# A change to a kernel

A Trainium2 kernel in raw Bass for eight cores. Each change is traced through the code before it is run; then its result is given, and at the end why.

## The inputs

From the reference program:

~~~python
kernel_name = 'mk_seq_postln_d1_jaxref_1024_cd908d'
def setup_inputs(seed: int = 0):
    np.random.seed(seed)
    _w = jnp.asarray
    def _L0_attn_setup():
        import jax, jax.numpy as jnp
        import numpy as np
        DIM = 1024
        NUM_HEADS = 16
        HEAD_DIM = DIM // NUM_HEADS
        WINDOW = 256
        SCALE = HEAD_DIM ** (-0.5)
        key = jax.random.key(seed)
        ks = jax.random.split(key, 5)
        B, L = (4, 4096)
        x = jax.random.normal(ks[0], (B, L, DIM), dtype=jnp.float32)
        q_w = jax.random.normal(ks[1], (DIM, DIM), dtype=jnp.float32) * DIM ** (-0.5)
        kv_w = jax.random.normal(ks[2], (2 * HEAD_DIM, DIM), dtype=jnp.float32) * DIM ** (-0.5)
        proj_w = jax.random.normal(ks[3], (DIM, DIM), dtype=jnp.float32) * DIM ** (-0.5)
        proj_b = jax.random.normal(ks[4], (DIM,), dtype=jnp.float32) * 0.01
        return {'x': x, 'q_w': q_w, 'kv_w': kv_w, 'proj_w': proj_w, 'proj_b': proj_b}
    _L0_attn_in = _L0_attn_setup()
    def _L0_ffn_setup():
        import jax, jax.numpy as jnp
        import numpy as np
        DIM = 1024
        HIDDEN = 3072
        SCALE = 1.0 / 127.0
        def _dequant(w_int, dtype):
            return w_int.astype(dtype) * jnp.asarray(SCALE, dtype)
        key = jax.random.key(seed)
        k_x, k_g, k_u, k_d = jax.random.split(key, 4)
        x = jax.random.normal(k_x, (4, 2048, DIM), dtype=jnp.float32)
        w_gate = jax.random.randint(k_g, (HIDDEN, DIM), -127, 128, dtype=jnp.int32)
        w_up = jax.random.randint(k_u, (HIDDEN, DIM), -127, 128, dtype=jnp.int32)
        w_down = jax.random.randint(k_d, (DIM, HIDDEN), -127, 128, dtype=jnp.int32)
        return {'x': x, 'w_gate': w_gate, 'w_up': w_up, 'w_down': w_down}
    _L0_ffn_in = _L0_ffn_setup()
    _d = {
        "L0_attn_x": _L0_attn_in["x"],
        "L0_attn_q_w": _L0_attn_in["q_w"],
        "L0_attn_kv_w": _L0_attn_in["kv_w"],
        "L0_attn_proj_w": _L0_attn_in["proj_w"],
        "L0_attn_proj_b": _L0_attn_in["proj_b"],
        "L0_ffn_w_gate": _L0_ffn_in["w_gate"],
        "L0_ffn_w_up": _L0_ffn_in["w_up"],
        "L0_ffn_w_down": _L0_ffn_in["w_down"],
    }
    _x0 = _d["L0_attn_x"]
    _d["L0_attn_x"] = jax.random.normal(jax.random.fold_in(jax.random.key(seed), 1), (1, 16384, 1024), dtype=_x0.dtype)
    del _x0
    return _d
~~~

## The kernel

This version passes the check below. Parts that the changes do not touch are left out, as marked.

~~~python
import numpy as np
from contextlib import ExitStack
import concourse.bass as bass
import concourse.mybir as mybir
from concourse.bass_utils import run_bass_kernel_spmd
F32 = mybir.dt.float32
BF16 = mybir.dt.bfloat16
I8 = mybir.dt.int8
AF = mybir.ActivationFunctionType
ALU = mybir.AluOpType
AX = mybir.AxisListType
NCORES = 8
DM = 1024
DC = 8
HID = 3072
HC = 24
NH = 16
HD = 64
WIN = 256
T = 2048
CT = 512
NCK = T // CT
NTC = CT // 128
NPAIR = 8
NWGU = 4
NRB = 4
NX2 = 6
NTB = 3
NE = 3
NSUB = 6
KSUB = HC // NSUB
NU = 16
QSCALE = 0.125
FS = 1.0 / 127.0
EPS = 1e-5
RN = 1.0 / DM
HW = [(h, wt) for h in range(2) for wt in range(2)]
def unit(u):
    c, i = divmod(u, NU)
    return i % NPAIR, 2 * c + i // NPAIR
def proj_rb(c, t):
    return t if c == 0 else t % 2
def down_rb(c, t):
    return 2 + t % 2
def x2_slot(c, t):
    return (4 * c + t) % NX2
def make_order():
    order = []
    late = []
    clock = [0]
    qn = [0]
    pairs = [0]
    def put(*step):
        order.append(step)
    def later(n, f):
        late.append((clock[0] + n, f))
    def tick(n=1):
        clock[0] += n
        now = [f for (at, f) in late if at <= clock[0]]
        late[:] = [(at, f) for (at, f) in late if at > clock[0]]
        for f in now:
            f()
    def flush():
        while late:
            tick()
    def q_bank():
        qn[0] += 1
        return 5 + qn[0] % 2
    def next_pair():
        pairs[0] += 1
        return 2 * (pairs[0] % 2)
    def kv(c):
        put("KV", c, q_bank())
        later(1, lambda: put("VT", c))
    def q(c, j):
        put("Q", c, j, q_bank())
    class Attn:
        def __init__(self, c, banks):
            self.u0, self.banks, self.k, self.due = NU * c, banks, 0, None
        def done(self):
            return self.k >= NU + 3
        def slot(self):
            k, u = self.k, self.u0 + self.k
            self.k += 1
            sb = self.banks[k % len(self.banks)]
            if 0 <= k - 2 < NU:
                put("AT", u - 2)
            if k < NU:
                put("S", u, sb)
            if 0 <= k - 3 < NU:
                put("AV", u - 3)
            if k < NU:
                put("softmax", u, sb)
            if 0 <= k - 1 < NU:
                self.due = u - 1
        def settle(self):
            if self.due is not None:
                put("norm", self.due)
                self.due = None
    def proj(c, t, d_out=3, d_tr=5):
        put("proj", c, t, next_pair())
        later(d_out, lambda: put("out1", c, t))
        later(d_tr, lambda: put("x2T", c, t))
    def gu(c, m):
        pb = next_pair()
        put("G", c, m, pb)
        yield
        put("U", c, m, pb)
        nxt = c * HC + m + NWGU - 1
        if c * HC + m > 0 and nxt < NCK * HC:
            put("wgu", nxt)
        yield
    def down(c, t):
        pb = next_pair()
        def fin():
            put("out2", c, t)
            put("store", c, t)
        for s in range(NSUB):
            put("down", c, t, pb, s)
            if s == NSUB - 1:
                later(2, fin)
            yield s
    for gm in range(NWGU):
        put("wgu", gm)
    put("wd", 0)
    put("wd", 1)
    for t in range(NTC):
        put("x0", 0, t)
    pro = []
    for c in range(NCK):
        pro.append(lambda c=c: kv(c))
        for j in range(NPAIR):
            pro.append(lambda c=c, j=j: q(c, j))
    att = Attn(0, (0, 2))
    n_hold = 5
    head, hold = pro[:-n_hold], pro[-n_hold:]
    started = 0
    nxt = 2.0
    for i, f in enumerate(head):
        f()
        tick()
        if i == 16:
            for t in range(NTC):
                put("bias", 0, t)
        while not att.done() and i >= nxt:
            att.slot()
            att.settle()
            nxt += 1.6
        if att.k >= 12 and started < 2 and i >= 20:
            proj(0, started)
            tick()
            started += 1
    while not att.done():
        att.slot()
        att.settle()
    while started < NTC:
        proj(0, started)
        tick()
        started += 1
    for f in hold:
        f()
        tick()
    flush()
    put("wd", 2)
    def chunk(c):
        for m in range(HC):
            yield from gu(c, m)
            if m in (8, 10):
                put("x0", c + 1, (m - 8) // 2)
            if m in (12, 14):
                put("bias", c + 1, (m - 12) // 2)
            if m in (17, 20):
                yield from project(c + 1, 0 if m == 17 else 1)
        for t in range(NTC):
            yield from down(c, t)
            if t < 2:
                yield from project(c + 1, t + 2)
    def project(c, t):
        put("proj", c, t, next_pair())
        yield
        later(3, lambda: put("out1", c, t))
        later(4, lambda: between.append(("x2T", c, t)))
        if t < 2:
            later(4, lambda: put("x0", c, t + 2))
            later(9, lambda: put("bias", c, t + 2))
        yield
    between = []
    for c in range(NCK - 1):
        att = Attn(c + 1, (5,))
        for beat, _ in enumerate(chunk(c)):
            if beat % 3 == 0 and not att.done():
                att.slot()
            elif between and beat % 3 == 1:
                put(*between.pop(0))
            tick()
            if beat % 3 == 1:
                att.settle()
        assert att.done()
        flush()
        while between:
            put(*between.pop(0))
    c = NCK - 1
    for m in range(HC):
        for _ in gu(c, m):
            tick()
    for t in range(NTC - 1):
        for _ in down(c, t):
            tick()
    pb = next_pair()
    for n in range(2):
        for s in range(NSUB):
            put("downh", c, NTC - 1, pb, n, s)
            tick()
# ... lines 214 to 217 left out
def psum_of(step):
    kind = step[0]
    if kind in ("KV", "Q"):
        return (step[-1],)
    if kind in ("S", "proj"):
        return (step[-1], step[-1] + 1)
    if kind in ("G", "U"):
# ... lines 225 to 229 left out
    if kind in ("VT", "AT", "x2T"):
        return (7,)
    return (4,) if kind == "AV" else ()
def bank_turns(order):
    turn, used = {}, [0] * 8
    for step in order:
        for b in psum_of(step):
            turn[use_of(step), b] = used[b]
            used[b] += 1
    return turn
def use_of(step):
    kind = step[0]
    if kind in ("KV", "VT", "S", "AT", "AV"):
        return (kind, step[1])
    if kind in ("Q", "proj", "x2T"):
        return (kind, step[1], step[2])
    if kind in ("G", "U"):
        return ("GU", step[1], step[2])
    return ("down", step[1], step[2])
def build_program():
    nc = bass.Bass("TRN2", target_bir_lowering=False)
    xtm_d = nc.dram_tensor("xtm", [T, DM], F32, kind="ExternalInput").ap()
    xfc_d = nc.dram_tensor("xfc", [NCK, 128, DC, CT], F32, kind="ExternalInput").ap()
    wq_d = nc.dram_tensor("wq", [NPAIR, 128, DC * 128], F32, kind="ExternalInput").ap()
    wkv_d = nc.dram_tensor("wkv", [128, DC * 128], F32, kind="ExternalInput").ap()
    wp_d = nc.dram_tensor("wp", [128, DC, DM], F32, kind="ExternalInput").ap()
    brep_d = nc.dram_tensor("brep", [128, DM], F32, kind="ExternalInput").ap()
    wgu_d = nc.dram_tensor("wgu", [HC, 128, 2, DC * 128], I8, kind="ExternalInput").ap()
    wd_d = nc.dram_tensor("wd", [128, HC, DM], I8, kind="ExternalInput").ap()
    y_d = nc.dram_tensor("y", [T, DM], F32, kind="ExternalOutput").ap()
    order = make_order()
# ... lines 261 to 263 left out
    qbank = {use_of(s): s[-1] for s in order if s[0] in ("KV", "Q")}
    LASTP = next(s[1] for s in order if s[0] == "lastout")
    LASTD = ("down", NCK - 1, NTC - 1)
    with ExitStack() as ctx:
        sb = lambda name, shape, dt: ctx.enter_context(nc.sbuf_tensor(name, shape, dt))
        sem = lambda name: ctx.enter_context(nc.semaphore(name))
# ... lines 270 to 275 left out
        kr_sb = sb("krep", [128, T], BF16)
# ... lines 277 to 287 left out
        rr_sb = sb("rr", [128, 4, 4], F32)
        ln_sb = sb("ln", [128, 4, 4], F32)
        lt_sb = sb("lt", [128, 12], F32)
        psall = ctx.enter_context(nc.psum_tensor("ps", [128, 8, 512], F32))
        H_v = H_sb[:, :].rearrange("p (m t) -> p m t", m=HC)
        wq_v = H_sb[:, 0:NPAIR * DC * 128].rearrange(
            "p (j k f) -> p j k f", j=NPAIR, k=DC)
        X2_v = H_sb[:, NPAIR * DC * 128:HC * CT].rearrange("p (k t) -> p k t", k=DC)
        X3_v = wd_sb[:, 20:24, :].rearrange("p a (k t) -> p (a k) t", t=CT)
        wkv_sb = x2s_sb[:, 4, :].rearrange("p (k f) -> p k f", k=DC)
        vtmp_sb = x2s_sb[:, 5, 0:CT]
        x2d_sb = QO_sb[:, 0, 0:DM]
        def xbuf(b):
            return X_sb[:, b, :, :] if b < 2 else (X2_v if b == 2 else X3_v)
        def bank(i):
            return psall[:, i, :]
        def bank2(i):
            return psall[:, i:i + 2, :]
        def bankB(i):
            return psall[:, i, :].bitcast(BF16)
        full = [sem(f"full{b}") for b in range(8)]
        free = [sem(f"free{b}") for b in range(8)]
        s_ident, s_consts, s_pool = sem("ident"), sem("consts"), sem("pool")
        s_vtmp, s_khi = sem("vtmp"), sem("khi")
        s_max, s_recip, s_norm = sem("rowmax"), sem("recip"), sem("norm")
        s_tanh = sem("tanh")
        s_sq, s_rstd, s_out = sem("sq"), sem("rstd"), sem("out")
        s_last = sem("lastv")
        s_lastc = sem("lastc")
        d_x = [[sem("x0a"), sem("x0b")], [sem("x1")], [sem("x2")], [sem("x3")]]
        d_wkv = sem("dwkv")
        d_wq = [sem(f"dwq{j}") for j in range(NPAIR)]
        d_wp = [sem(f"dwp{h}") for h in range(2)]
        d_wd = [sem(f"dwd{h}") for h in range(3)]
        d_wgu = [sem(f"dwgu{q}") for q in range(NWGU)]
        d_x0 = [sem(f"dx0{r}") for r in range(NRB)]
        d_bias = [sem(f"dbias{r}") for r in range(NRB)]
        d_st = [sem(f"dst{r}") for r in range(NRB)]
        d_last = [sem(f"dlast{n}") for n in range(2)]
        def got(use, b):
            return turn[use, b] + 1
        def x0_loads(c, t):
            return sum(1 for s in order[:order.index(("x0", c, t)) + 1]
                       if s[0] == "x0" and proj_rb(s[1], s[2]) == proj_rb(c, t))
        def stores(c, t):
            return sum(1 for s in order[:order.index(("store", c, t))]
                       if s[0] == "store" and down_rb(s[1], s[2]) == down_rb(c, t)) \
                if (c, t) != LASTD[1:] else \
                sum(1 for s in order if s[0] == "store" and down_rb(s[1], s[2]) == down_rb(c, t))
        x0_n = {(c, t): x0_loads(c, t) for c in range(NCK) for t in range(NTC)}
        st_n = {(c, t): stores(c, t) for c in range(NCK) for t in range(NTC)}
        ln_n = {}
        for s in order:
            if s[0] == "proj" or (s[0] == "down" and s[4] == NSUB - 1):
                ln_n["LN1" if s[0] == "proj" else "LN2", s[1], s[2]] = len(ln_n)
        out_n = {}
        for s in order:
            if s[0] in ("out1", "out2"):
                out_n["LN1" if s[0] == "out1" else "LN2", s[1], s[2]] = len(out_n) + 1
        CONSTS = [0.0, 1.0, -0.5]
        for i, cv in enumerate(CONSTS):
            nc.const_aps.register(F32, float(cv), cpool[:, i:i + 1])
        neghalf = cpool[:, 2:3]
        def tensor_program(t):
            def claim(use, b):
                if turn[use, b] > 0:
                    t.wait_ge(free[b], turn[use, b])
            def group(out, pieces, done=None, tpos=None):
                last = None
                for i, (lhs, rhs) in enumerate(pieces):
                    last = t.matmul(out, lhs, rhs, start=i == 0,
                                    stop=i == len(pieces) - 1, tile_position=tpos)
                if done is not None:
                    last.then_inc(done, 1)
            t.wait_ge(s_ident, 1)
            for _ in range(56):
                t.matmul(bank(0)[:, 0:128], identB[:, :], identB[:, :],
                         start=True, stop=True)
            x_seen = set()
            def wait_x(c, part):
                if (c, part) not in x_seen:
                    x_seen.add((c, part))
                    t.wait_ge(d_x[c][part], 16)
            for step in order:
                kind = step[0]
                if kind == "KV":
                    _, c, b = step
                    if c == 0:
                        t.wait_ge(d_wkv, 16)
                    claim(("KV", c), b)
                    for k in range(DC):
                        if k % 4 == 0:
                            wait_x(c, k // 4 if c == 0 else 0)
                        mm = t.matmul(bank(b)[:, 0:CT], wkv_sb[:, k, :], xbuf(c)[:, k, :],
                                      start=k == 0, stop=k == DC - 1)
                    mm.then_inc(full[b], 1)
                elif kind == "VT":
                    c = step[1]
                    claim(("VT", c), 7)
                    if c == 0:
                        t.wait_ge(s_ident, 2)
                    t.wait_ge(s_vtmp, c + 1)
                    for i in range(4):
                        mm = t.transpose(bankB(7)[:, i * 64:(i + 1) * 64],
                                         vtmp_sb[64:128, i * 128:(i + 1) * 128],
                                         identB2[64:128, 0:64])
                    mm.then_inc(full[7], 1)
                elif kind == "Q":
                    _, c, j, b = step
                    if c == 0:
                        t.wait_ge(d_wq[j], 16)
                    claim(("Q", c, j), b)
                    group(bank(b)[:, 0:CT],
                          [(wq_v[:, j, k, :], xbuf(c)[:, k, :]) for k in range(DC)],
                          full[b])
                elif kind == "S":
                    _, u, b = step
                    j, w = unit(u)
                    c = w // 2
                    qb, kb = qbank["Q", c, j], qbank["KV", c]
                    claim(("S", u), b)
                    claim(("S", u), b + 1)
                    if u < NU:
                        t.wait_ge(free[qb], got(("Q", c, j), qb))
                    if u % NU == 0:
                        if c > 0:
                            for jj in range(6, 8):
                                t.wait_ge(free[qbank["Q", c, jj]],
                                          got(("Q", c, jj), qbank["Q", c, jj]))
                        t.wait_ge(free[kb], got(("KV", c), kb))
                    for wt in range(2):
                        for h in range(2):
# ... lines 420 to 425 left out
                            if wt == 1:
                                mm.then_inc(full[b + h], 1)
                elif kind == "AT":
                    u = step[1]
                    claim(("AT", u), 7)
                    t.wait_ge(s_norm, u + 1)
                    for h in range(2):
                        for cc in range(2):
                            for wt in range(2):
                                off = h * 512 + cc * 256 + wt * 128
                                mm = t.transpose(
                                    bankB(7)[:, off:off + 128],
                                    e_sb[:, u % NE, 2 * h + wt, cc * 128:(cc + 1) * 128],
                                    identB[:, :])
                    mm.then_inc(full[7], 1)
                elif kind == "AV":
                    u = step[1]
                    j, w = unit(u)
                    claim(("AV", u), 4)
                    t.wait_ge(free[7], got(("AT", u), 7))
                    if u % NU in (0, NPAIR):
                        t.wait_ge(free[7], got(("VT", w // 2), 7))
                    half = u % 2
                    for cc in range(2):
                        for h in range(2):
                            mm = t.matmul(
                                bank(4)[h * 64:(h + 1) * 64, half * 256:(half + 1) * 256],
                                vt_sb[:, 2 * w + cc, :], at_sb[:, u % 2, 2 * h + cc, :],
                                start=cc == 0, stop=cc == 1, tile_position=(0, h * 64))
                    mm.then_inc(full[4], 1)
                elif kind == "proj":
                    _, c, ti, b = step
                    use = ("proj", c, ti)
                    if c == 0 and ti == 0:
                        t.wait_ge(d_wp[0], 16)
                        t.wait_ge(d_wp[1], 16)
                    claim(use, b)
                    claim(use, b + 1)
                    t.wait_ge(free[4], got(("AV", NU * c + NPAIR * (ti // 2) + NPAIR - 1), 4))
                    tok = slice(c * CT + ti * 128, c * CT + (ti + 1) * 128)
                    for k in range(DC):
                        for n in range(2):
# ... lines 468 to 470 left out
                            if k == DC - 1:
                                mm.then_inc(full[b + n], 1)
                elif kind == "x2T":
                    _, c, ti = step
                    claim(("x2T", c, ti), 7)
                    t.wait_ge(s_out, out_n["LN1", c, ti])
                    for k in range(DC):
                        mm = t.transpose(bankB(7)[:, k * 128:(k + 1) * 128],
                                         x2s_sb[:, x2_slot(c, ti), k * 128:(k + 1) * 128],
                                         identB[:, :])
                    mm.then_inc(full[7], 1)
                elif kind in ("G", "U"):
                    _, c, m, b = step
                    gm = c * HC + m
                    a = 0 if kind == "G" else 1
                    if m == 0 and a == 0:
                        t.wait_ge(free[7], got(("x2T", c, NTC - 1), 7))
                    if a == 0:
                        t.wait_ge(d_wgu[gm % NWGU], 16 * (gm // NWGU + 1))
# ... lines 490 to 494 left out
                elif kind == "down":
# ... lines 496 to 501 left out
                    if ti == 0:
                        if c == 0 and s in (0, 2, 4):
                            t.wait_ge(d_wd[s // 2], 16)
                        hb = pair["GU", c, ks[-1]] + 1
                        t.wait_ge(free[hb], got(("GU", c, ks[-1]), hb))
                        hb = pair["GU", c, ks[-2]] + 1
                        t.wait_ge(free[hb], got(("GU", c, ks[-2]), hb))
                    for k in ks:
                        for n in range(2):
# ... lines 511 to 514 left out
                            if k == HC - 1:
                                mm.then_inc(full[b + n], 1)
                elif kind == "downh":
                    _, c, ti, b, n, s = step
# ... lines 519 to 525 left out
                    if s == NSUB - 1:
                        mm.then_inc(full[b + n], 1)
        def vector_program(v):
            lt = lambda i: lt_sb[:, i:i + 1]
            def ln_head(name, c, ti, b, use, rb, other, scale):
                n = ln_n[name, c, ti]
                st = ln_sb[:, n % 4, :]
                r = rb_sb[:, rb, :]
                v.wait_ge(full[b + 1], got(use, b + 1))
                v.scalar_tensor_tensor(
                    r.rearrange("p (a w) -> p a w", a=2), bank2(b), scale,
                    other.rearrange("p (a w) -> p a w", a=2),
                    ALU.mult, ALU.add, accum_out=st[:, 0:1]).then_inc(free[b], 1)
                v.wait_ge(free[b], got(use, b))
                v.tensor_scalar_mul(st[:, 1:2], st[:, 0:1], -RN).then_inc(free[b + 1], 1)
            def ln_tail(name, c, ti, rb, dst):
                n = ln_n[name, c, ti]
                st = ln_sb[:, n % 4, :]
                v.wait_ge(s_rstd, n + 1)
                v.tensor_scalar(dst, rb_sb[:, rb, :], st[:, 1:2], st[:, 3:4],
                                ALU.add, ALU.mult).then_inc(s_out, 1)
            for step in order:
                kind = step[0]
                if kind == "KV":
                    _, c, b = step
                    cs = slice(c * CT, (c + 1) * CT)
                    v.wait_ge(full[b], got(("KV", c), b))
                    v.tensor_copy(vtmp_sb[64:128, :],
                                  bank(b)[64:128, :]).then_inc(s_vtmp, 1)
                    v.wait_ge(s_khi, c + 1)
                    v.tensor_copy(kr_sb[0:64, cs], bank(b)[0:64, :]).then_inc(free[b], 1)
                elif kind == "VT":
                    c = step[1]
                    v.wait_ge(full[7], got(("VT", c), 7))
                    v.tensor_copy(
                        vt_sb[:, 4 * c:4 * c + 4, :],
                        bankB(7)[:, 0:256].rearrange("p (c d) -> p c d", c=4)
                    ).then_inc(free[7], 1)
                elif kind == "Q" and step[2] % 2 == 1:
                    _, c, j, b = step
                    v.wait_ge(full[b], got(("Q", c, j), b))
                    v.tensor_scalar_mul(QO_sb[:, j, c * CT:(c + 1) * CT],
                                        bank(b)[:, 0:CT], QSCALE).then_inc(free[b], 1)
                elif kind == "softmax":
                    _, u, b = step
                    v.wait_ge(full[b + 1], got(("S", u), b + 1))
                    v.tensor_reduce(
                        nm_sb[:, u % 4, :],
                        bank2(b).rearrange("p a (t u) -> p (a t) u", t=2),
                        AX.X, ALU.max, negate=True).then_inc(s_max, 1)
                elif kind == "norm":
                    u = step[1]
                    b = sbank[u] + 1
                    v.wait_ge(free[b], got(("S", u), b))
                    v.reciprocal(rr_sb[:, u % 4, :],
                                 sums_sb[:, u % 4, :]).then_inc(s_recip, 1)
                    v.wait_ge(s_recip, u + 1)
                    for x in range(4):
                        mul = v.tensor_scalar_mul(e_sb[:, u % NE, x, :],
                                                  e_sb[:, u % NE, x, :],
                                                  rr_sb[:, u % 4, x:x + 1])
                    mul.then_inc(s_norm, 1)
                elif kind == "AT":
                    u = step[1]
                    v.wait_ge(full[7], got(("AT", u), 7))
                    v.tensor_copy(
                        at_sb[:, u % 2, :, :],
                        bankB(7)[:, 0:1024].rearrange("p (x w) -> p x w", x=4)
                    ).then_inc(free[7], 1)
                elif kind == "proj":
                    _, c, ti, b = step
                    v.wait_ge(d_bias[proj_rb(c, ti)], 16 * x0_n[c, ti])
                    ln_head("LN1", c, ti, b, ("proj", c, ti), proj_rb(c, ti),
                            rb_sb[:, proj_rb(c, ti), :], 1.0)
                elif kind == "out1":
                    _, c, ti = step
                    ln_tail("LN1", c, ti, proj_rb(c, ti), x2s_sb[:, x2_slot(c, ti), :])
                elif kind == "x2T":
                    _, c, ti = step
                    v.wait_ge(full[7], got(("x2T", c, ti), 7))
                    v.tensor_copy(
                        xbuf((c + 1) % 2)[:, :, ti * 128:(ti + 1) * 128],
                        bankB(7)[:, 0:1024].rearrange("p (k w) -> p k w", k=DC)
                    ).then_inc(free[7], 1)
                elif kind == "U":
                    _, c, m, b = step
# ... lines 612 to 614 left out
                    v.scalar_tensor_tensor(
                        tb_sb[:, gm % NTB, :], tb_sb[:, gm % NTB, :], 1.0,
                        bank(b)[:, 0:CT], ALU.add, ALU.mult).then_inc(free[b], 1)
                    v.wait_ge(full[b + 1], got(use, b + 1))
                    v.wait_ge(free[b], got(use, b))
                    v.scalar_tensor_tensor(
                        H_v[:, m, :], tb_sb[:, gm % NTB, :], 0.5 * FS * FS,
                        bank(b + 1)[:, 0:CT], ALU.mult, ALU.mult).then_inc(free[b + 1], 1)
                elif kind == "down" and step[4] == NSUB - 1:
                    _, c, ti, b, _ = step
# ... lines 625 to 631 left out
                elif kind == "lasth":
# ... lines 633 to 635 left out
                    if n == 0:
                        v.wait_ge(d_st[down_rb(c, ti)], 16 * st_n[c, ti])
                    v.wait_ge(full[b + n], got(LASTD, b + n))
                    v.scalar_tensor_tensor(
                        rb_sb[:, down_rb(c, ti), half], bank(b + n), FS,
# ... lines 641 to 666 left out
        def scalar_program(s):
            lt = lambda i: lt_sb[:, i:i + 1]
            s.wait_ge(s_consts, 1)
            s.activation(cpool[:, 4:5], cpool[:, 0:1], AF.Exp)
            def square(name, c, ti, rb):
                n = ln_n[name, c, ti]
                st = ln_sb[:, n % 4, :]
                use = ("proj" if name == "LN1" else "down", c, ti)
                b = pair[use] + 1
                s.wait_ge(free[b], got(use, b))
                old = 4 * c + ti - NX2
                if name == "LN1" and old >= 0:
                    s.wait_ge(s_sq, ln_n["LN2", old // 4, old % 4] + 1)
                s.activation(x2s_sb[:, x2_slot(c, ti), :], rb_sb[:, rb, :], AF.Square,
                             bias=st[:, 1:2], accum_out=st[:, 2:3]).then_inc(s_sq, 1)
            for step in order:
                kind = step[0]
                if kind == "KV":
                    _, c, b = step
                    s.wait_ge(s_vtmp, c + 1)
                    s.activation(kr_sb[64:128, c * CT:(c + 1) * CT], bank(b)[0:64, :],
                                 AF.Copy).then_inc(s_khi, 1)
                elif kind == "Q" and step[2] % 2 == 0:
                    _, c, j, b = step
                    s.wait_ge(full[b], got(("Q", c, j), b))
                    s.activation(QO_sb[:, j, c * CT:(c + 1) * CT], bank(b)[:, 0:CT],
                                 AF.Copy, scale=QSCALE).then_inc(free[b], 1)
                elif kind == "softmax":
                    _, u, b = step
                    s.wait_ge(s_max, u + 1)
                    for x, (h, wt) in enumerate(HW):
                        ex = s.activation(
                            e_sb[:, u % NE, x, :], bank(b + h)[:, wt * 256:(wt + 1) * 256],
                            AF.Exp, bias=nm_sb[:, u % 4, x:x + 1],
                            accum_out=sums_sb[:, u % 4, x:x + 1])
                        if wt == 1:
                            ex.then_inc(free[b + h], 1)
                elif kind == "AV":
                    u = step[1]
                    j, w = unit(u)
                    half = u % 2
                    s.wait_ge(full[4], got(("AV", u), 4))
                    s.activation(QO_sb[:, j, w * 256:(w + 1) * 256],
                                 bank(4)[:, half * 256:(half + 1) * 256],
                                 AF.Copy).then_inc(free[4], 1)
                elif kind == "proj":
                    _, c, ti, b = step
                    square("LN1", c, ti, proj_rb(c, ti))
                elif kind == "down" and step[4] == NSUB - 1:
                    square("LN2", step[1], step[2], down_rb(step[1], step[2]))
                elif kind == "G":
                    _, c, m, b = step
                    gm = c * HC + m
                    s.wait_ge(full[b], got(("GU", c, m), b))
                    s.activation(tb_sb[:, gm % NTB, :], bank(b)[:, 0:CT], AF.Tanh,
                                 scale=0.5 * FS).then_inc(s_tanh, 1)
                elif kind == "lasth":
                    n = step[2]
                    half = slice(n * 512, (n + 1) * 512)
                    s.wait_ge(s_last, 2 + n)
                    s.activation(x2d_sb[:, half], rb_sb[:, down_rb(*LASTD[1:]), half],
                                 AF.Square, bias=lt(2),
                                 accum_out=lt(3 + n)).then_inc(s_lastc, 1)
                    if n == 0:
                        s.activation(cpool[:, 4:5], cpool[:, 1:2], AF.Sqrt)
                elif kind == "lastout":
                    s.wait_ge(s_last, 8)
                    s.activation(lt(9), lt(8), AF.Sqrt, scale=RN,
                                 bias=lt(7)).then_inc(s_lastc, 1)
                    _, c, ti = LASTD
                    row0 = c * CT + ti * 128
# ... lines 738 to 740 left out
        def gpsimd_program(g):
            g.dma_start(X_sb[:, 0, 0:4, :], xfc_d[0, :, 0:4, :]).then_inc(d_x[0][0], 16)
            g.dma_start(wkv_sb, wkv_d.rearrange("p (k f) -> p k f", k=DC)).then_inc(d_wkv, 16)
            g.dma_start(X_sb[:, 0, 4:8, :], xfc_d[0, :, 4:8, :]).then_inc(d_x[0][1], 16)
            for i, cv in enumerate(CONSTS):
                last = g.memset(cpool[:, i:i + 1], float(cv))
# ... lines 747 to 757 left out
            for j in range(NPAIR):
                g.dma_start(wq_v[:, j, :, :],
                            wq_d[j, :, :].rearrange("p (k f) -> p k f", k=DC)
                            ).then_inc(d_wq[j], 16)
            g.dma_start(X_sb[:, 1, :, :], xfc_d[1, :, :, :]).then_inc(d_x[1][0], 16)
            g.dma_start(X2_v, xfc_d[2, :, :, :]).then_inc(d_x[2][0], 16)
            for h in range(2):
                g.dma_start(wp_sb[:, 4 * h:4 * h + 4, :],
                            wp_d[:, 4 * h:4 * h + 4, :]).then_inc(d_wp[h], 16)
            g.dma_start(X3_v, xfc_d[3, :, :, :]).then_inc(d_x[3][0], 16)
            def rstd(name, c, ti):
                n = ln_n[name, c, ti]
                st = ln_sb[:, n % 4, :]
                g.wait_ge(s_sq, n + 1)
                g.tensor_scalar(st[:, 2:3], st[:, 2:3], RN, EPS,
                                ALU.mult, ALU.add).then_inc(s_pool, 1)
                g.wait_ge(s_pool, 3 + n)
                g.tensor_tensor(st[:, 3:4], st[:, 2:3], neghalf, ALU.pow).then_inc(s_rstd, 1)
            for step in order:
                kind = step[0]
                if kind == "wgu":
                    gm = step[1]
                    if gm >= NWGU:
                        old = ("GU", (gm - NWGU) // HC, (gm - NWGU) % HC)
                        b = pair[old] + 1
                        g.wait_ge(full[b], got(old, b))
                    g.dma_start(wgu_sb[:, gm % NWGU, :, :, :],
                                wgu_d[gm % HC, :, :, :].rearrange("p a (k f) -> p a k f", k=DC)
                                ).then_inc(d_wgu[gm % NWGU], 16)
                elif kind == "wd":
                    h = step[1]
                    if h == 2:
                        b = qbank["Q", 3, 7]
                        g.wait_ge(full[b], got(("Q", 3, 7), b))
                    g.dma_start(wd_sb[:, 8 * h:8 * h + 8, :],
                                wd_d[:, 8 * h:8 * h + 8, :]).then_inc(d_wd[h], 16)
                elif kind == "bias":
                    _, c, ti = step
                    rb = proj_rb(c, ti)
                    g.wait_ge(d_x0[rb], 16 * x0_n[c, ti])
                    g.dma_start(rb_sb[:, rb, :], brep_d[:, :],
                                accum_op=ALU.add).then_inc(d_bias[rb], 16)
                elif kind == "proj":
                    rstd("LN1", step[1], step[2])
                elif kind == "down" and step[4] == NSUB - 1:
                    rstd("LN2", step[1], step[2])
        def sync_program(y):
            for step in order:
                kind = step[0]
                if kind == "x0":
                    _, c, ti = step
                    row0 = c * CT + ti * 128
                    if c == 0 and ti == 0:
                        y.wait_ge(d_wp[1], 16)
                    elif c > 0:
                        before = [s for s in order[:order.index(step)] if s[0] == "x0"
                                  and proj_rb(s[1], s[2]) == proj_rb(c, ti)][-1]
                        y.wait_ge(s_out, out_n["LN1", before[1], before[2]])
                    y.dma_start(rb_sb[:, proj_rb(c, ti), :],
                                xtm_d[row0:row0 + 128, :]).then_inc(d_x0[proj_rb(c, ti)], 16)
                elif kind == "store":
                    _, c, ti = step
                    row0 = c * CT + ti * 128
                    y.wait_ge(s_out, out_n["LN2", c, ti])
                    y.dma_start(y_d[row0:row0 + 128, :],
                                rb_sb[:, down_rb(c, ti), :]).then_inc(d_st[down_rb(c, ti)], 16)
# ... lines 824 to 828 left out
            for r in (2, 3):
                y.wait_ge(d_st[r], 16 * sum(1 for s in order if s[0] == "store"
                                            and down_rb(s[1], s[2]) == r))
            for n in range(2):
                y.wait_ge(d_last[n], 16)
# ... lines 834 to 841 left out
_NC_CACHE = []
# ... lines 843 to 845 left out
    def kmaj(wT, kc):
        return np.ascontiguousarray(
            wT.reshape(kc, 128, wT.shape[1]).transpose(1, 0, 2))
    def tile_w(wT, mc, kc):
        return np.ascontiguousarray(
            wT.reshape(kc, 128, mc, 128).transpose(2, 1, 0, 3).reshape(
                mc, 128, kc * 128))
# ... lines 853 to 877 left out
~~~

## The check

Each version is built for the chip and then run in the instruction-level simulator with its race detector on. The run must end, and the outputs must be finite and agree with the reference within bounds. A version can fail by a data race, a semaphore race, a deadlock, NaN or inf, wrong values, a read of memory that it has not written, or a refusal by the build. The simulator fills memory that was never written with NaN and refuses most reads of bytes that still belong to an earlier tile.

## Change 1, to the kernel above

~~~diff
--- before.py
+++ after.py
@@ -30,6 +30,8 @@
 NSUB = 6
 KSUB = HC // NSUB
 NU = 16
+PROJ_AFTER = (24, 28, 32, 33)
+OUT, TR = 3, 4
 QSCALE = 0.125
 FS = 1.0 / 127.0
 EPS = 1e-5
@@ -48,8 +50,8 @@
     order = []
     late = []
     clock = [0]
-    qn = [0]
-    pairs = [0]
+    taken = [-4, -3, -2, -1]
+    between = []
     def put(*step):
         order.append(step)
     def later(n, f):
@@ -63,44 +65,36 @@
     def flush():
         while late:
             tick()
-    def q_bank():
-        qn[0] += 1
-        return 5 + qn[0] % 2
+    def next_bank():
+        b = min(range(4), key=lambda i: taken[i])
+        taken[b] = len(order)
+        return b
     def next_pair():
-        pairs[0] += 1
-        return 2 * (pairs[0] % 2)
-    def kv(c):
-        put("KV", c, q_bank())
-        later(1, lambda: put("VT", c))
-    def q(c, j):
-        put("Q", c, j, q_bank())
+        b = min((0, 2), key=lambda i: max(taken[i:i + 2]))
+        taken[b] = taken[b + 1] = len(order)
+        return b
     class Attn:
-        def __init__(self, c, banks):
-            self.u0, self.banks, self.k, self.due = NU * c, banks, 0, None
+        def __init__(self, c):
+            self.u0, self.k, self.due = NU * c, 0, None
         def done(self):
             return self.k >= NU + 3
         def slot(self):
             k, u = self.k, self.u0 + self.k
             self.k += 1
-            sb = self.banks[k % len(self.banks)]
             if 0 <= k - 2 < NU:
                 put("AT", u - 2)
             if k < NU:
-                put("S", u, sb)
+                put("S", u, 5)
             if 0 <= k - 3 < NU:
                 put("AV", u - 3)
             if k < NU:
-                put("softmax", u, sb)
+                put("softmax", u, 5)
             if 0 <= k - 1 < NU:
                 self.due = u - 1
         def settle(self):
             if self.due is not None:
                 put("norm", self.due)
                 self.due = None
-    def proj(c, t, d_out=3, d_tr=5):
-        put("proj", c, t, next_pair())
-        later(d_out, lambda: put("out1", c, t))
-        later(d_tr, lambda: put("x2T", c, t))
     def gu(c, m):
         pb = next_pair()
         put("G", c, m, pb)
@@ -122,46 +116,24 @@
             yield s
     for gm in range(NWGU):
         put("wgu", gm)
+    for t in range(NTC):
+        put("x0", 0, t)
+        put("bias", 0, t)
     put("wd", 0)
     put("wd", 1)
-    for t in range(NTC):
-        put("x0", 0, t)
-    pro = []
-    for c in range(NCK):
-        pro.append(lambda c=c: kv(c))
-        for j in range(NPAIR):
-            pro.append(lambda c=c, j=j: q(c, j))
-    att = Attn(0, (0, 2))
-    n_hold = 5
-    head, hold = pro[:-n_hold], pro[-n_hold:]
-    started = 0
-    nxt = 2.0
-    for i, f in enumerate(head):
-        f()
-        tick()
-        if i == 16:
-            for t in range(NTC):
-                put("bias", 0, t)
-        while not att.done() and i >= nxt:
-            att.slot()
-            att.settle()
-            nxt += 1.6
-        if att.k >= 12 and started < 2 and i >= 20:
-            proj(0, started)
-            tick()
-            started += 1
-    while not att.done():
-        att.slot()
-        att.settle()
-    while started < NTC:
-        proj(0, started)
-        tick()
-        started += 1
-    for f in hold:
-        f()
-        tick()
-    flush()
-    put("wd", 2)
+    def inputs():
+        n = 0
+        for c in range(NCK):
+            for j in range(-1, NPAIR):
+                if j < 0:
+                    put("KV", c, next_bank())
+                    later(2, lambda c=c: between.append(("VT", c)))
+                else:
+                    put("Q", c, j, next_bank())
+                yield
+                if n in PROJ_AFTER:
+                    yield from project(0, PROJ_AFTER.index(n))
+                n += 1
     def chunk(c):
         for m in range(HC):
             yield from gu(c, m)
@@ -176,17 +148,33 @@
             if t < 2:
                 yield from project(c + 1, t + 2)
     def project(c, t):
-        put("proj", c, t, next_pair())
+        pb = next_pair()
+        put("proj", c, t, pb)
         yield
-        later(3, lambda: put("out1", c, t))
-        later(4, lambda: between.append(("x2T", c, t)))
-        if t < 2:
-            later(4, lambda: put("x0", c, t + 2))
-            later(9, lambda: put("bias", c, t + 2))
         yield
-    between = []
+        put("ln1", c, t, pb)
+        later(OUT, lambda: put("out1", c, t))
+        later(TR, lambda: between.append(("x2T", c, t)))
+        if c > 0 and t < 2:
+            later(2, lambda: put("x0", c, t + 2))
+            later(7, lambda: put("bias", c, t + 2))
+    att = Attn(0)
+    due = 2
+    for beat, _ in enumerate(inputs()):
+        tick()
+        if beat == due and not att.done():
+            att.slot()
+            att.settle()
+            due += 2 if att.k < NU else 1
+        elif between:
+            put(*between.pop(0))
+    put("wd", 2)
+    while late or between:
+        tick()
+        while between:
+            put(*between.pop(0))
     for c in range(NCK - 1):
-        att = Attn(c + 1, (5,))
+        att = Attn(c + 1)
         for beat, _ in enumerate(chunk(c)):
             if beat % 3 == 0 and not att.done():
                 att.slot()
@@ -308,7 +296,7 @@
         full = [sem(f"full{b}") for b in range(8)]
         free = [sem(f"free{b}") for b in range(8)]
         s_ident, s_consts, s_pool = sem("ident"), sem("consts"), sem("pool")
-        s_vtmp, s_khi = sem("vtmp"), sem("khi")
+        s_khi = sem("khi")
         s_max, s_recip, s_norm = sem("rowmax"), sem("recip"), sem("norm")
         s_tanh = sem("tanh")
         s_sq, s_rstd, s_out = sem("sq"), sem("rstd"), sem("out")
@@ -338,8 +326,8 @@
         st_n = {(c, t): stores(c, t) for c in range(NCK) for t in range(NTC)}
         ln_n = {}
         for s in order:
-            if s[0] == "proj" or (s[0] == "down" and s[4] == NSUB - 1):
-                ln_n["LN1" if s[0] == "proj" else "LN2", s[1], s[2]] = len(ln_n)
+            if s[0] == "ln1" or (s[0] == "down" and s[4] == NSUB - 1):
+                ln_n["LN1" if s[0] == "ln1" else "LN2", s[1], s[2]] = len(ln_n)
         out_n = {}
         for s in order:
             if s[0] in ("out1", "out2"):
@@ -386,7 +374,8 @@
                     claim(("VT", c), 7)
                     if c == 0:
                         t.wait_ge(s_ident, 2)
-                    t.wait_ge(s_vtmp, c + 1)
+                    kb = qbank["KV", c]
+                    t.wait_ge(free[kb], got(("KV", c), kb))
                     for i in range(4):
                         mm = t.transpose(bankB(7)[:, i * 64:(i + 1) * 64],
                                          vtmp_sb[64:128, i * 128:(i + 1) * 128],
@@ -550,8 +539,7 @@
                     _, c, b = step
                     cs = slice(c * CT, (c + 1) * CT)
                     v.wait_ge(full[b], got(("KV", c), b))
-                    v.tensor_copy(vtmp_sb[64:128, :],
-                                  bank(b)[64:128, :]).then_inc(s_vtmp, 1)
+                    v.tensor_copy(vtmp_sb[64:128, :], bank(b)[64:128, :])
                     v.wait_ge(s_khi, c + 1)
                     v.tensor_copy(kr_sb[0:64, cs], bank(b)[0:64, :]).then_inc(free[b], 1)
                 elif kind == "VT":
@@ -592,7 +580,7 @@
                         at_sb[:, u % 2, :, :],
                         bankB(7)[:, 0:1024].rearrange("p (x w) -> p x w", x=4)
                     ).then_inc(free[7], 1)
-                elif kind == "proj":
+                elif kind == "ln1":
                     _, c, ti, b = step
                     v.wait_ge(d_bias[proj_rb(c, ti)], 16 * x0_n[c, ti])
                     ln_head("LN1", c, ti, b, ("proj", c, ti), proj_rb(c, ti),
@@ -683,7 +671,7 @@
                 kind = step[0]
                 if kind == "KV":
                     _, c, b = step
-                    s.wait_ge(s_vtmp, c + 1)
+                    s.wait_ge(full[b], got(("KV", c), b))
                     s.activation(kr_sb[64:128, c * CT:(c + 1) * CT], bank(b)[0:64, :],
                                  AF.Copy).then_inc(s_khi, 1)
                 elif kind == "Q" and step[2] % 2 == 0:
@@ -709,7 +697,7 @@
                     s.activation(QO_sb[:, j, w * 256:(w + 1) * 256],
                                  bank(4)[:, half * 256:(half + 1) * 256],
                                  AF.Copy).then_inc(free[4], 1)
-                elif kind == "proj":
+                elif kind == "ln1":
                     _, c, ti, b = step
                     square("LN1", c, ti, proj_rb(c, ti))
                 elif kind == "down" and step[4] == NSUB - 1:
@@ -797,7 +785,7 @@
                     g.wait_ge(d_x0[rb], 16 * x0_n[c, ti])
                     g.dma_start(rb_sb[:, rb, :], brep_d[:, :],
                                 accum_op=ALU.add).then_inc(d_bias[rb], 16)
-                elif kind == "proj":
+                elif kind == "ln1":
                     rstd("LN1", step[1], step[2])
                 elif kind == "down" and step[4] == NSUB - 1:
                     rstd("LN2", step[1], step[2])
@@ -808,7 +796,7 @@
                     _, c, ti = step
                     row0 = c * CT + ti * 128
                     if c == 0 and ti == 0:
-                        y.wait_ge(d_wp[1], 16)
+                        y.wait_ge(d_x[2][0], 16)
                     elif c > 0:
                         before = [s for s in order[:order.index(step)] if s[0] == "x0"
                                   and proj_rb(s[1], s[2]) == proj_rb(c, ti)][-1]
~~~

### Trace

1. The diff, in order.
   - Constants `PROJ_AFTER`, `OUT`, `TR` are added.
   - `q_bank` becomes `next_bank` over PSUM banks 0..3; `next_pair` picks the older of pairs (0,1) and (2,3).
   - `Attn` always uses banks 5 and 6.
   - The prologue becomes the generator `inputs()`, with VT and x2T put through `between`. The x0 and bias steps of chunk 0 move ahead of `wd`.
   - `project` splits the consumer into a new step `ln1`, two beats after `proj`; vector, scalar, gpsimd and `ln_n` follow it.
   - `s_vtmp` goes. VT waits `free[kb]`, and the scalar KV waits `full[b]`.
   - The first x0 load waits `d_x[2][0]` in place of `d_wp[1]`.

2. Prologue beats. `due` starts at 2 and rises by 2 while `att.k < NU`. Slot k runs at beat 2+2k, so k=0 at 2, k=10 at 22, k=15 at 32. Slots 16, 17, 18 run at 33, 34, 35. S(u) at beat 2+2u needs Q(0,u%8). Q(0,j) is put at beat j+1, so S(0) at 2 follows Q(0,0) at 1, and S(7) at 16 follows Q(0,7) at 8. No S precedes its Q on the tensor queue.

3. Does any `proj` wait for an AV that lies later on the same tensor queue? It waits `got(("AV", NU * c + NPAIR * (ti // 2) + NPAIR - 1), 4)`: AV(7) for t=0,1 and AV(15) for t=2,3. AV(u) belongs to slot u+3, so AV(7) is at beat 22 and AV(15) at beat 35. Step n=24 yields at beat 24, so proj(0,0) is put for beat 25. Its two yields take 25 and 26; n=25..28 take 27..30. proj(0,1) takes 31 and 32; n=29..32 take 33..36. proj(0,2) is put for beat 37, after AV(15) at 35. proj(0,3) follows n=33 (beat 39) at beat 40. All four are behind their AVs, by two beats at the tightest.

4. VT timing. KV(0) is put at clock 0; `later(2)` fires in the tick of beat 1, and beat 1 is no slot, so VT(0) goes out there, well before AV(0) at slot 3 (beat 8). KV(1) at beat 9 becomes due at beat 10, a slot beat, so VT(1) goes at 11. VT(2) goes at 19. KV(3) is n=27 at beat 29, and VT(3) goes at 31. Each VT precedes the next KV.

5. Is `vtmp_sb` complete when VT reads it? The copy to it no longer increments anything; the following `kr_sb[0:64, cs]` copy increments `free[b]`, and VT waits `free[kb]`. Both are Vector instructions on one queue, which the Trainium skill's PSUM page calls strict FIFO. A completion of the second thus stands for the first, as `mul.then_inc(s_norm, 1)` stands for four multiplies. For overwrite, vector waits `full[7]` at VT(c) before it reaches KV(c+1). The buffer is covered both ways.

6. Do vector and scalar collide on the KV bank? After `full[b]`, vector reads `bank(b)[64:128, :]` while scalar reads `bank(b)[0:64, :]`. Those are quadrants 2-3 against 0-1. The PSUM page of the Trainium skill says a collision is per bank and quadrant, with different quadrants measured clean. Vector's own read of 0:64 comes after `v.wait_ge(s_khi, c + 1)`, so the shared quadrants are serialised. The bank is released only by that last vector copy, after scalar's read. Scalar's `full[b]` wait also covers the matmul that fills the bank.

7. Banks 0..3 are now shared by KV, Q, proj, G/U and down. `bank_turns` counts uses from `psum_of`, and `claim` waits for `free[b]` to equal the number of earlier uses. KV, Q and ln1 each release each of their banks once. The increments of one `free[b]` come from scalar or vector, but the next user starts only after the count of the last, so no two are unordered. The 56 warm-up matmuls write bank 0, where KV(0) now lands first. Both are TensorE, whose matmuls complete in order, and KV starts with `start=k == 0`. `psum_of` on `ln1` falls through to `()`; its middle lines are left out, but the printed final return has no case for it.

8. Can a bank be taken again between `proj` and `ln1`? `project` is entered by `yield from`, so `inputs` or `chunk` puts nothing between them; only slots and `between` run, on banks 4 to 7. The vector reaches `ln1` before any consumer of the next user of the pair.

9. x2T(0,t) writes `xbuf(1)`, which held input chunk 1. KV(1) and Q(1,*) are n=9..17, and proj starts after n=24; the x2T transpose follows those reads on tensor, and vector copies after `full[7]`. `x2s_sb` slots 4 and 5 alias `wkv_sb` and `vtmp_sb`; LN1 of chunk 0 uses slots 0..3, and slot 4 is first overwritten for (1,0) inside `chunk(0)`, after KV(3) and VT(3). H over `wq_v` and `X2_v` is written at U, after all Q on tensor. `wd` 2 waits `full` of Q(3,7) before overwriting X3.

10. `OUT` and `TR`. ln1(0,0) is put at clock 27, so out1 comes at 30 and x2T joins `between` at 31, behind out1. ln1(0,3) is put at clock 42; out1 fires at 45 in the closing `while late or between`, and x2T follows before `chunk(0)`. `ln_n` is numbered by ln1 order, which vector, scalar and gpsimd all follow, so `s_sq`, `s_pool` and `s_rstd` thresholds still match. Four statistic slots suffice, since out1 trails by three ticks.

11. Does `later(2)` for x0, ahead of out1 at 3, stall or race? Sync waits `s_out` at `out_n["LN1", ...]`, so the load cannot overwrite `rb_sb` early. out1 needs vector and gpsimd's ln1, none of which waits on that load. The bias at +7 is behind ln1 on gpsimd, and ln1(c,t+2) comes after a down, more than 7 ticks later for both t. No cycle forms.

12. Front-loaded bias. gpsimd waits `d_x0`, whose first load waits `d_x[2][0]`. That DMA is issued by gpsimd ahead of its step loop, so gpsimd does not wait on itself. The target is `rb_sb` rows 0..3, first used there. The accumulate waits for the load's full 16.

13. Main loop. A chunk has 48+8+24 = 80 beats, 27 slots, enough for 19. AV(7) comes at beat 30, before project at beat 36; AV(15) at 54, before project at 58. x2T for c+1 goes to the other X buffer than the one G reads.

14. Forecast: parts of several programs are left out, but no printed line is left open. The riskiest new access is the concurrent read of the KV bank by vector and scalar, closed by the separate quadrants and `v.wait_ge(s_khi, c + 1)`. The tightest ordering of a proj after its AV, proj(0,2) after AV(15), holds by two beats. A pass is expected.

Verdict before the run: it passes the check (chance of passing: 85 in 100).

### Result

The version passed the check. It also gave the right result on a Trainium2 chip.

## Why change 1 passed

A near version failed with a data race:

~~~text
PsumBankConflict: PSUM bank conflict (core 0): DVE READ(ps) and the earlier Activation READ(ps) both use PSUM bank 0, partitions 0-31, and nothing orders them: the earlier instruction is Activation instruction #2 and engine DVE is only synchronized with Activation instructions through #0.
Prior Instruction I-6561 : ACT Activation out=[dt.bfloat16@krep_set+131072:[[2048, 64], [1, 512]]] in=[dt.float32@ps_set:[[4096, 64], [1, 512]], 0, 1, 0] func=ActivationFunctionType.Copy  update:S[khi]++1
Current Instruction I-5048 : DVE TensorCopy out=[dt.bfloat16@krep_set:[[2048, 64], [1, 512]]] in=[dt.float32@ps_set:[[4096, 64], [1, 512]]] 
~~~

From that version to this one:

~~~diff
--- before.py
+++ after.py
@@ -540,8 +540,7 @@
                     cs = slice(c * CT, (c + 1) * CT)
                     v.wait_ge(full[b], got(("KV", c), b))
-                    v.tensor_copy(kr_sb[0:64, cs], bank(b)[0:64, :])
+                    v.tensor_copy(vtmp_sb[64:128, :], bank(b)[64:128, :])
                     v.wait_ge(s_khi, c + 1)
-                    v.tensor_copy(vtmp_sb[64:128, :],
-                                  bank(b)[64:128, :]).then_inc(free[b], 1)
+                    v.tensor_copy(kr_sb[0:64, cs], bank(b)[0:64, :]).then_inc(free[b], 1)
                 elif kind == "VT":
                     c = step[1]
~~~

The easiest place to break is the read of the KV bank. The change removes `s_vtmp`, so scalar now starts on `bank(b)[0:64, :]` after `full[b]`, the same wait that starts vector.

In this version vector first runs `v.tensor_copy(vtmp_sb[64:128, :], bank(b)[64:128, :])`. That is the upper two quadrants, while scalar reads the lower two. Vector reaches `bank(b)[0:64, :]` only after `v.wait_ge(s_khi, c + 1)`, which scalar's copy increments. That last vector copy also carries the increment of `free[b]`, so it covers all three reads before the bank is claimed again and before VT reads `vtmp_sb`.

The near version had the two vector copies the other way round: the copy of partitions 0 to 63 stood before the `s_khi` wait. The message names that pair, the Activation into krep that updates `khi` and the DVE TensorCopy into krep, on bank 0, partitions 0-31, with nothing ordering them.

The rule comes from the message and from the PSUM page of the Trainium skill: two engines may not use one bank and quadrant at once, reads against reads included, while different quadrants are clean. By that page the near version would raise a collision on a chip if the reads overlapped; not run.

The trace in hindsight. The forecast was right. Step 6 decided it, naming the quadrants and `s_khi`.

Step 4 is false in "VT(3) goes at 31". `x2T` of (0,0) was registered at clock 27 and VT(3) at 29, both due at 31. `between` pops `x2T` at beat 31; beats 32 to 35 are slots, so VT(3) goes at 36. It still precedes every AV that reads chunk 3.

Step 8 is false in "only slots and `between` run": `tick` also fires `late`. The last `down` of t=0 is at beat 57, so `out2` and `store` are put at beat 58, between `proj` and `ln1`. They take no bank in the printed lines.

The run agrees with the schedule and aliasing closures of steps 9 to 13. Step 7 leaned on partly omitted `psum_of`.

To carry over. When a change lets two engines start on one PSUM bank after the same semaphore, check each engine's first access by quadrant, and that every later access to a shared quadrant follows the other engine's increment.
